# A change to a kernel

A Trainium2 kernel in Tile. Each change is traced through the code before it is run; then its result is given, and at the end why.

## The inputs

From the reference program:

~~~python
kernel_name = 'mk_conv_attn_hybrid_d2_conv_nchw96_e6d9df'
~~~

The reference program's inputs, by name, type and shape:

~~~text
x: float32 [8, 96, 64, 64]
L0_conv_norm_w: float32 [96]
L0_conv_norm_b: float32 [96]
L0_conv_in_proj_w: float32 [384, 96]
L0_conv_in_proj_b: float32 [384]
L0_conv_conv_w: float32 [192, 1, 3, 3]
L0_conv_conv_b: float32 [192]
L0_conv_x_proj_w: float32 [4, 38, 192]
L0_conv_dt_proj_w: float32 [4, 192, 6]
L0_conv_dt_proj_b: float32 [4, 192]
L0_conv_A_log: float32 [4, 192, 16]
L0_conv_Ds: float32 [4, 192]
L0_conv_out_norm_w: float32 [192]
L0_conv_out_norm_b: float32 [192]
L0_conv_out_proj_w: float32 [96, 192]
L0_conv_out_proj_b: float32 [96]
L1_attn_Wqkv: float32 [96, 288]
L1_attn_bqkv: float32 [288]
L1_attn_Wff: float32 [96, 96]
L1_attn_bff: float32 [96]
L1_ffn_W1: float32 [384, 96]
L1_ffn_b1: float32 [384]
L1_ffn_W2: float32 [96, 384]
L1_ffn_b2: float32 [96]
~~~

## The kernel

This version passes the check below. Parts that the changes do not touch are left out, as marked.

~~~python
from contextlib import ExitStack
import numpy as np
import concourse.bass as bass
import concourse.tile as tile
from concourse import mybir
from concourse._compat import with_exitstack
from concourse.masks import make_identity
F32 = mybir.dt.float32
F16 = mybir.dt.float16
BF16 = mybir.dt.bfloat16
F8 = mybir.dt.float8e5
AF = mybir.ActivationFunctionType
ALU = mybir.AluOpType
PSUM = bass.MemoryType.PSUM
DRAM = bass.MemoryType.DRAM
DIM = 96
DI = 192
NS = 16
RK = 6
KD = 4
HH = 64
L = HH * HH
F = 512
# ... lines 24 to 30 stand in the diff
    nc = tc.nc
    x, out = a["x"], a["out"]
    npair = x.shape[0] // 2
    const = ctx.enter_context(tc.tile_pool(name="const", bufs=1))
    dram = ctx.enter_context(tc.tile_pool(name="scratch", bufs=2, space=DRAM))
    def load(name, shape, dtype=F32, part=None):
        t = const.tile(shape, dtype, name=f"c_{name}")
        nc.sync.dma_start(t if part is None else t[part], a[name])
        return t
    nc.scalar.preload_act_table_set(LOGEXP)
    ident = const.tile([128, 128], F32, name="ident")
    make_identity(nc, ident)
    eps5 = const.tile([128, 1], F32, name="eps5")
    nc.vector.memset(eps5, 1e-5)
    gmat = load("gmat", [DIM, DIM])
# ... lines 46 to 75 stand in the diff
    b2q = const.tile([DIM, 1], F32, name="b2q")
    with tc.tile_pool(name="wprep", bufs=1) as wp:
        w1 = wp.tile([DIM, HID], F32, name="w1")
        nc.sync.dma_start(w1, a["w1T"])
        nc.vector.tensor_copy(w1q, w1, saturate=False)
        w2 = wp.tile([128, 3, DIM], F32, name="w2")
        nc.sync.dma_start(w2, a["w2T"])
        nc.vector.tensor_copy(w2q, w2, saturate=False)
        b1 = wp.tile([128, 3], F32, name="b1")
        nc.sync.dma_start(b1, a["b1"])
        b18 = wp.tile([128, 3], F8, name="b18")
        nc.vector.tensor_copy(b18, b1, saturate=False)
        nc.vector.tensor_copy(b1q, b18)
        b2 = wp.tile([DIM, 1], F32, name="b2")
        nc.sync.dma_start(b2, a["b2"])
        b28 = wp.tile([DIM, 1], F8, name="b28")
        nc.vector.tensor_copy(b28, b2, saturate=False)
        nc.vector.tensor_copy(b2q, b28)
    def half(T):
        return 1 if T == 2 else 0
    def front(pair, xi, zs, ybuf):
        with ExitStack() as st:
            p1 = st.enter_context(tc.tile_pool(name="p1", bufs=1))
            tmp = st.enter_context(tc.tile_pool(name="p1t", bufs=2))
            ps = st.enter_context(tc.tile_pool(name="p1ps", bufs=4, space=PSUM))
            diag = p1.tile([128, 2, 9, 128], F32, name="diag")
            for j in range(2):
                for t in range(9):
                    nc.vector.tensor_scalar(
                        diag[:, j, t, :], ident, convw[:, j, t : t + 1], None, ALU.mult
                    )
            pad = [t.rearrange("p (h w) -> p h w", w=HH + 2) for t in ybuf]
            for t in ybuf:
                nc.gpsimd.memset(t, 0.0)
            xts = []
            for b in range(2):
                xt = p1.tile([DIM, L], F32, name="xt", bufs=2)
# ... lines 113 to 115 left out
                for c in range(NCH):
                    nc.vector.bn_stats(bst[:, c, :], xt[:, bass.ts(c, F)])
                mv = tmp.tile([DIM, 2], F32, name="mv")
                nc.vector.bn_aggr(mv, bst.rearrange("p c s -> p (c s)"))
                gps = ps.tile([128, F], F32, name="gps", tag="ps")
                nc.tensor.matmul(gps[:DIM, 0:1], gmat, mv[:, 0:1], start=True, stop=True)
                gm = tmp.tile([DIM, 1], F32, name="gm")
                nc.vector.tensor_copy(gm, gps[:DIM, 0:1])
                gd = tmp.tile([DIM, 1], F32, name="gd")
                nc.vector.tensor_tensor(gd, mv[:, 0:1], gm, ALU.subtract)
                gv = tmp.tile([DIM, 1], F32, name="gv")
                nc.vector.scalar_tensor_tensor(gv, gd, gd, mv[:, 1:2], ALU.mult, ALU.add)
                vps = ps.tile([128, F], F32, name="vps", tag="ps")
                nc.tensor.matmul(vps[:DIM, 0:1], gmat, gv, start=True, stop=True)
                gr = tmp.tile([DIM, 1], F32, name="gr")
                nc.scalar.activation(gr, vps[:DIM, 0:1], AF.Ln, bias=eps5[:DIM])
                nc.scalar.activation(gr, gr, AF.Exp, scale=-0.5)
                nc.vector.tensor_scalar(xt, xt, gm, gr, ALU.subtract, ALU.mult)
                for c in range(NCH):
                    cs = bass.ts(c, F)
                    cps = ps.tile([128, F], F32, name="cps", tag="ps")
                    nc.tensor.matmul(cps[:DIM], c96, xt[:, cs], start=True, stop=True)
                    sq = tmp.tile([DIM, F], F32, name="sq")
                    nc.scalar.activation(sq, cps[:DIM], AF.Square)
                    vp = ps.tile([128, F], F32, name="vp", tag="ps")
                    nc.tensor.matmul(vp[:DIM], j96, sq, start=True, stop=True)
                    rs = tmp.tile([DIM, F], F32, name="rs")
                    nc.scalar.activation(rs, vp[:DIM], AF.Ln, bias=eps5[:DIM])
                    nc.scalar.activation(rs, rs, AF.Exp, scale=-0.5)
                    nc.vector.tensor_tensor(xt[:, cs], cps[:DIM], rs, ALU.mult)
                    nc.vector.tensor_scalar(xt[:, cs], xt[:, cs], nw, nb, ALU.mult, ALU.add)
            for b in range(2):
                xt = xts[b]
                lo = slice(64 * b, 64 * b + 64)
# ... lines 150 to 184 stand in the diff
                    pc = ps.tile([128, F], F32, name="pc", tag="ps")
                    for t in range(9):
                        dy, dx = divmod(t, 3)
                        nc.tensor.matmul(
                            pc, diag[:, half(T), t, :],
# ... lines 190 to 393 stand in the diff
            big = st.enter_context(tc.tile_pool(name="tb", bufs=1))
            tmp = st.enter_context(tc.tile_pool(name="tt", bufs=3))
            ps = st.enter_context(tc.tile_pool(name="tps", bufs=6, space=PSUM))
            psm = st.enter_context(tc.tile_pool(name="tpm", bufs=1, space=PSUM))
            def bank(name):
                return ps.tile([128, F], F32, name=name, tag="ps")
            def norm(src, dst, **kw):
                cp = bank("ncp")
                nc.tensor.matmul(cp[:DIM], c96, src, start=True, stop=True)
                sq = tmp.tile([DIM, F], F32, name="nsq")
                nc.scalar.activation(sq, cp[:DIM], AF.Square)
                vp = bank("nvp")
                nc.tensor.matmul(vp[:DIM], j96, sq, start=True, stop=True)
                rs = tmp.tile([DIM, F], F32, name="nrs")
                nc.scalar.activation(rs, vp[:DIM], AF.Ln, bias=eps5[:DIM])
                nc.scalar.activation(rs, rs, AF.Exp, scale=-0.5)
                nc.vector.tensor_tensor(dst, cp[:DIM], rs, ALU.mult, **kw)
            tn = [big.tile([DIM + 1, L], F32, name=f"tn{b}") for b in range(2)]
            for b in range(2):
                nc.gpsimd.memset(tn[b][DIM : DIM + 1], 1.0)
            pm = [psm.tile([128, F], F32, name=f"pm{b}", tag=f"pm{b}") for b in range(2)]
            nblk = L // 128
            for c in range(NCH):
                for b in range(2):
                    norm(t1[b][:, bass.ts(c, F)], tn[b][0:DIM, bass.ts(c, F)])
                for b in range(2):
                    for i in range(2 * c, 2 * c + 2):
                        pk = bank("pk")
                        for j in range(2):
                            nc.tensor.matmul(
                                pk[:, j * 2 * DIM : (j + 1) * 2 * DIM],
                                tn[b][:, bass.ts(2 * i + j, 128)], wkv, start=True, stop=True,
# ... lines 426 to 451 left out
            def ffn(b, c):
                cs = bass.ts(c, F)
                pa = bank("pa")
                nc.tensor.matmul(pa[:DIM], hm[b], tn[b][:, cs], start=True, stop=True)
                t2 = tmp.tile([DIM, F], F32, name="t2")
                nc.vector.tensor_tensor(t2, t1[b][:, cs], pa[:DIM], ALU.add)
                tq = tmp.tile([DIM, F], F8, name="tq")
                norm(t2, tq, saturate=False)
                yield
                hq = tmp.tile([128, 3, F], F8, name="hq")
                for m in range(3):
                    p1 = bank("pf1")
                    nc.tensor.matmul(p1, w1q[:, bass.ts(m, 128)], tq, start=True, stop=True)
                    h16 = tmp.tile([128, F], F16, name="h16")
                    nc.scalar.activation(h16, p1, AF.Copy)
                    nc.vector.tensor_scalar(h16, h16, b1q[:, m : m + 1], 0.0, ALU.add, ALU.max)
                    nc.vector.tensor_copy(hq[:, m], h16, saturate=False)
                yield
                p2 = bank("pf2")
                for m in range(3):
                    nc.tensor.matmul(
                        p2[:DIM], w2q[:, m], hq[:, m], start=(m == 0), stop=(m == 2)
                    )
                y16 = tmp.tile([DIM, F], F16, name="y16")
                nc.scalar.activation(y16, p2[:DIM], AF.Copy)
                nc.vector.tensor_scalar(y16, y16, b2q, None, ALU.add)
                ot = tmp.tile([DIM, F], F32, name="ot")
                nc.gpsimd.tensor_tensor(ot, t2, y16, ALU.add)
                nc.sync.dma_start(out[2 * pair + b, :, cs], ot)
            going = []
            work = [(b, c) for c in range(NCH) for b in range(2)]
            for i in range(len(work) + 2):
                if i < len(work):
# ... lines 485 to 504 stand in the diff
        return np.ascontiguousarray(
            np.stack([v[:128], np.concatenate([v[128:], v[128:]])], axis=1)
        )
    d = {}
    x = np.asarray(i["x"], f)
    d["x"] = np.ascontiguousarray(x.reshape(x.shape[0], DIM, L))
    d["nw"] = np.asarray(i["L0_conv_norm_w"], f).reshape(DIM, 1)
# ... lines 512 to 548 stand in the diff
    waug = np.concatenate([wqkv, bqkv[None]], axis=0)
    d["wkv"] = np.ascontiguousarray(waug[:, DIM:])
    d["wqT"] = np.ascontiguousarray(waug[:, :DIM].T)
    d["wff"] = np.asarray(i["L1_attn_Wff"], f)
    d["bff"] = np.asarray(i["L1_attn_bff"], f).reshape(1, DIM)
    d["w1T"] = np.ascontiguousarray(np.asarray(i["L1_ffn_W1"], f).T)
    d["b1"] = np.ascontiguousarray(np.asarray(i["L1_ffn_b1"], f).reshape(3, 128).T)
    d["w2T"] = np.ascontiguousarray(
        np.asarray(i["L1_ffn_W2"], f).T.reshape(3, 128, DIM).transpose(1, 0, 2)
    )
    d["b2"] = np.asarray(i["L1_ffn_b2"], f).reshape(DIM, 1)
    e = np.arange(DIM)
    d["gmat"] = ((e[:, None] // 3 == e[None] // 3) / 3.0).astype(f)
# ... lines 562 to 585 stand in the diff
    import concourse.tile as _tile
    from concourse import mybir as _mybir
    from concourse.bass_utils import run_bass_kernel_spmd as _run
    arrays = {f"in_{n}_dram": v for n, v in _lay_out(inputs).items()}
    shape = tuple(inputs["x"].shape)
    nc = _bacc.Bacc("TRN2", target_bir_lowering=False, num_devices=1)
    aps = {}
    for n, v in arrays.items():
        t = nc.dram_tensor(n, v.shape, _mybir.dt.from_np(v.dtype), kind="ExternalInput")
        aps[n[3:-5]] = t.ap()
    o = nc.dram_tensor("out_0_dram", (shape[0], DIM, L), F32, kind="ExternalOutput")
    aps["out"] = o.ap()
    with _tile.TileContext(nc) as tc:
        vss_attn_ffn(tc, aps)
    r = _run(nc, [arrays], core_ids=[0])
    return r.results[0]["out_0_dram"].reshape(shape)
~~~

## The check

Each version is built for the chip and then run in the instruction-level simulator with its race detector on. The run must end, and the outputs must be finite and agree with the reference within bounds. A version can fail by a data race, a semaphore race, a deadlock, NaN or inf, wrong values, a read of memory that it has not written, or a refusal by the build. The simulator fills memory that was never written with NaN and refuses most reads of bytes that still belong to an earlier tile. Tile gives a tile its slot at its first write; tiles of one tag take their slots in the order in which the code first writes them, while other ready work may be reordered; a deadlock over slots is found when the kernel is built. The race detector takes semaphore waits and drains, with what follows from them, as order. Queue order serves between TensorE's matmuls and transposes, except in the row-tile case below; on another engine it does not order a compute instruction's write after an earlier compute instruction's read, whatever the distance. It also counts as data races, when nothing orders them, two engines on one PSUM bank and 32-partition quadrant, reads included; two matmuls from different row tiles of one tiling mode into one bank and quadrant; and two Pool instructions in which different Q7 cores both read or both write the same 16 partitions, the cores being counted from each operand's start partition. A wait on an engine's compute instruction covers its earlier compute instructions. Most reads of SBUF or PSUM bytes last written under another tensor's name are refused, padding included.

## Change 1, to the kernel above

~~~diff
--- before.py
+++ after.py
@@ -24,7 +24,13 @@
 NCH = L // F
 ROWS = F // HH
 HID = 384
-HG = 4
+TC = 128
+NT = L // TC
+NR = 4
+NI = 12
+SEG = TC + 1
+W6 = 6 * SEG
+HQ = TC // 4
 LOGEXP = "natural_log_exp_and_others"
 @with_exitstack
 def vss_attn_ffn(ctx: ExitStack, tc: tile.TileContext, a: dict):
@@ -46,30 +52,40 @@
     c96 = load("c96", [DIM, DIM])
     j96 = load("j96", [DIM, DIM])
     hmask = load("hmask", [DIM, DIM])
-    c192 = load("c192", [128, 6, 128])
-    j192 = load("j192", [128, 6, 128])
-    sel = load("sel", [128, 3, NS, 128], BF16)
+    c192 = load("c192", [DIM, 2, DIM])
+    j192 = load("j192", [DIM, DIM])
     nw = load("nw", [DIM, 1])
     nb = load("nb", [DIM, 1])
     winT = load("winT", [DIM, 2 * DI])
-    inb = load("inb", [128, 2, 2])
+    inb = load("inb", [128, 2])
+    inz = load("inz", [DIM, 2])
     convw = load("convw", [128, 2, 9])
     convb = load("convb", [128, 2])
     dtb = load("dtb", [128, KD, 2])
-    ds = load("ds", [128, 2, KD])
-    onw = load("onw", [128, 2])
-    onb = load("onb", [128, 2])
-    woT = load("woT", [128, 2, DIM])
+    xw = load("xw", [128, KD, 3, 76])
+    dtw = const.tile([128, KD, 3, 128], F32, name="dtw")
+    nc.sync.dma_start(dtw[64:76], a["dtw"])
+    ds = load("ds", [DIM, 2, KD])
+    onw = load("onw", [DIM, 2])
+    onb = load("onb", [DIM, 2])
+    woT = load("woT", [DIM, 2, DIM])
     outb = load("outb", [DIM, 1])
     wkv = load("wkv", [DIM + 1, 2 * DIM])
     wqT = load("wqT", [DIM, DIM + 1])
     wff = load("wff", [DIM, DIM])
     bff = load("bff", [DIM + 1, DIM], part=slice(DIM, DIM + 1))
-    amat = load("alog", [128, KD, 2, NS])
-    nc.scalar.activation(amat, amat, AF.Exp)
-    nc.vector.tensor_scalar(amat, amat, -1.0, None, ALU.mult)
-    dsum = const.tile([128, 2], F32, name="dsum")
+    dsum = const.tile([DIM, 2], F32, name="dsum")
     nc.vector.tensor_reduce(dsum, ds, mybir.AxisListType.X, ALU.add)
+    awd = dram.tile([KD, 128, NI * 128], F32, name="awd", bufs=1)
+    with tc.tile_pool(name="aprep", bufs=2) as wp:
+        amask = wp.tile([128, NI * 128], F32, name="amask", bufs=1)
+        nc.sync.dma_start(amask, a["amask"])
+        for k in range(KD):
+            aw = wp.tile([128, NI * 128], F32, name="awp")
+            nc.sync.dma_start(aw, a["alog"][k])
+            nc.scalar.activation(aw, aw, AF.Exp)
+            nc.vector.tensor_tensor(aw, aw, amask, ALU.mult)
+            nc.sync.dma_start(awd[k], aw)
     w1q = const.tile([DIM, HID], F8, name="w1q")
     w2q = const.tile([128, 3, DIM], F8, name="w2q")
     b1q = const.tile([128, 3], F32, name="b1q")
@@ -150,35 +166,31 @@
                 for c in range(NCH):
                     cs = bass.ts(c, F)
                     r0 = c * ROWS
-                    for j in range(2):
-                        pm = ps.tile([128, F], F32, name="pm", tag="ps")
+                    pm = ps.tile([128, F], F32, name="pm", tag="ps")
+                    nc.tensor.matmul(pm, winT[:, 0:128], xt[:, cs], start=True, stop=True)
+                    pl = ps.tile([128, F], F32, name="pl", tag="ps")
+                    nc.tensor.matmul(pl[lo], winT[:, 128:DI], xt[:, cs], start=True, stop=True)
+                    nc.scalar.activation(
+                        pad[b][:, r0 + 1 : r0 + 1 + ROWS, 1 : HH + 1],
+                        pm.rearrange("p (h w) -> p h w", w=HH),
+                        AF.Identity, bias=inb[:, 0:1],
+                    )
+                    nc.scalar.activation(
+                        pad[2][lo, r0 + 1 : r0 + 1 + ROWS, 1 : HH + 1],
+                        pl[lo].rearrange("p (h w) -> p h w", w=HH),
+                        AF.Identity, bias=inb[lo, 1:2],
+                    )
+                    zt = tmp.tile([DIM, 2, F], F32, name="zt")
+                    for g in range(2):
+                        pz = ps.tile([128, F], F32, name="pz", tag="ps")
                         nc.tensor.matmul(
-                            pm, winT[:, j * DI : j * DI + 128], xt[:, cs], start=True, stop=True
-                        )
-                        pl = ps.tile([128, F], F32, name="pl", tag="ps")
-                        nc.tensor.matmul(
-                            pl[lo], winT[:, j * DI + 128 : (j + 1) * DI], xt[:, cs],
+                            pz[:DIM], winT[:, DI + g * DIM : DI + (g + 1) * DIM], xt[:, cs],
                             start=True, stop=True,
                         )
-                        if j == 0:
-                            nc.scalar.activation(
-                                pad[b][:, r0 + 1 : r0 + 1 + ROWS, 1 : HH + 1],
-                                pm.rearrange("p (h w) -> p h w", w=HH),
-                                AF.Identity, bias=inb[:, 0, 0:1],
-                            )
-                            nc.scalar.activation(
-                                pad[2][lo, r0 + 1 : r0 + 1 + ROWS, 1 : HH + 1],
-                                pl[lo].rearrange("p (h w) -> p h w", w=HH),
-                                AF.Identity, bias=inb[lo, 0, 1:2],
-                            )
-                        else:
-                            zt = tmp.tile([128, 2, F], F32, name="zt")
-                            nc.scalar.activation(zt[:, 0], pm, AF.Silu, bias=inb[:, 1, 0:1])
-                            nc.scalar.activation(
-                                zt[lo, 1], pl[lo], AF.Silu, bias=inb[lo, 1, 1:2]
-                            )
-                            nc.sync.dma_start(zs[b, :, cs], zt[:, 0])
-                            nc.sync.dma_start(zs[2, lo, cs], zt[lo, 1])
+                        nc.scalar.activation(
+                            zt[:, g], pz[:DIM], AF.Silu, bias=inz[:, g : g + 1]
+                        )
+                    nc.sync.dma_start(zs[b, :, :, cs].rearrange("g p l -> p g l"), zt)
             for T in range(3):
                 for c in range(NCH):
                     r0 = c * ROWS
@@ -190,204 +202,309 @@
                             pad[T][:, r0 + dy : r0 + dy + ROWS, dx : dx + HH],
                             start=(t == 0), stop=(t == 8),
                         )
-                    silu = nc.scalar.activation(
+                    nc.scalar.activation(
                         xi[T][:, bass.ts(c, F)], pc, AF.Silu, bias=convb[:, half(T) : half(T) + 1]
                     )
-            with tc.issue_after(silu.ins):
-                nc.scalar.preload_act_table_set(LOGEXP)
-    def scan(xi, y):
+    def spread(dst, T, src):
+        if T < 2:
+            nc.sync.dma_start(dst(DI * T, 128), src)
+        else:
+            for b in range(2):
+                nc.sync.dma_start(dst(DI * b + 128, 64), src[64 * b : 64 * b + 64])
+    def prepare(xi, us, dl, du, bs, cs_):
         with ExitStack() as st:
-            wk = st.enter_context(tc.tile_pool(name="wk", bufs=2))
-            pr = st.enter_context(tc.tile_pool(name="pr", bufs=1))
-            wt = st.enter_context(tc.tile_pool(name="wt", bufs=3))
-            psb = st.enter_context(tc.tile_pool(name="psb", bufs=3, space=PSUM))
-            psc = st.enter_context(tc.tile_pool(name="psc", bufs=2, space=PSUM))
-            psy = st.enter_context(tc.tile_pool(name="psy", bufs=2, space=PSUM))
-            psm = st.enter_context(tc.tile_pool(name="psm", bufs=1, space=PSUM))
-            def view(t, k, c):
-                if k % 2 == 0:
-                    return t[:, bass.ts(c, F)].rearrange("p (h w) -> p h w", w=HH)
-                return t.rearrange("p (h w) -> p w h", w=HH)[:, bass.ts(c, ROWS), :]
-            def rows(t):
-                return t.rearrange("p (h w) -> p h w", w=HH)
+            tmp = st.enter_context(tc.tile_pool(name="p2", bufs=3))
+            ps = st.enter_context(tc.tile_pool(name="p2ps", bufs=3, space=PSUM))
+            pd = st.enter_context(tc.tile_pool(name="p2pd", bufs=4, space=PSUM))
+            for T in range(3):
+                spread(lambda o, n: us[o : o + n], T, xi[T])
+            dlv = dl.rearrange("k c s r i t -> k c (s r i) t")
+            duv = du.rearrange("k c s r i t -> k c (s r i) t")
+            for o in range(2):
+                for c in range(NCH):
+                    cs = bass.ts(c, F)
+                    if o == 0:
+                        u = [t[:, cs] for t in xi]
+                    else:
+                        u = []
+                        for T in range(3):
+                            ut = tmp.tile([128, F], F32, name=f"u{T}", bufs=2)
+                            nc.gpsimd.tensor_copy(
+                                ut.rearrange("p (w h) -> p w h", h=HH),
+                                xi[T].rearrange("p (h w) -> p w h", w=HH)[:, bass.ts(c, ROWS), :],
+                            )
+                            u.append(ut)
+                    for k in (o, o + 2):
+                        pt = ps.tile([128, F], F32, name="pt")
+                        for T in range(3):
+                            nc.tensor.matmul(
+                                pt[:76], xw[:, k, T], u[T], start=(T == 0), stop=(T == 2)
+                            )
+                        S = tmp.tile([128, F], F32, name="S")
+                        nc.scalar.activation(S[:76], pt[:76], AF.Copy)
+                        nc.sync.dma_start(bs[k, :, cs], S[0:32])
+                        nc.sync.dma_start(cs_[k, :, cs], S[32:64])
+                        for T in range(3):
+                            pq = pd.tile([128, F], F32, name="pq")
+                            nc.tensor.matmul(
+                                pq, dtw[64:76, k, T], S[64:76], start=True, stop=True
+                            )
+                            d = tmp.tile([128, F], F32, name="delta")
+                            nc.scalar.activation(
+                                d, pq, AF.Softplus, bias=dtb[:, k, half(T) : half(T) + 1]
+                            )
+                            q = tmp.tile([128, F], F32, name="du")
+                            nc.vector.tensor_tensor(q, d, u[T], ALU.mult)
+                            j = slice(c * F // TC, (c + 1) * F // TC)
+                            for v, t in ((dlv, d), (duv, q)):
+                                spread(
+                                    lambda o, n: v[k, j, o : o + n].rearrange("j p t -> p j t"),
+                                    T, t.rearrange("p (j t) -> p j t", t=TC),
+                                )
+            nc.scalar.preload_act_table_set(LOGEXP)
+    def scan(dl, du, bs, cs_, ys):
+        with ExitStack() as st:
+            st.enter_context(tc.manual_schedule())
+            one = st.enter_context(tc.tile_pool(name="s1", bufs=1))
+            wk = st.enter_context(tc.tile_pool(name="s2", bufs=2))
+            ring = st.enter_context(tc.tile_pool(name="s4", bufs=4))
+            pp = st.enter_context(tc.tile_pool(name="sps", bufs=1, space=PSUM))
+            da = [pp.tile([128, 2 * F], F32, name=f"da{i}") for i in range(3)]
+            yp = [pp.tile([128, F], F32, name=f"yp{i}") for i in range(2)]
+            cw = [one.tile([128, 8, TC], F32, name=f"cw{i}") for i in range(3)]
+            for t in da + yp:
+                nc.vector.memset(t, 0.0)
+            for t in cw:
+                nc.vector.memset(t, 0.0)
             steps = []
             for k in range(KD):
-                order = range(NCH) if k < 2 else range(NCH - 1, -1, -1)
+                order = range(NT) if k < 2 else range(NT - 1, -1, -1)
                 steps += [(k, c, i == 0) for i, c in enumerate(order)]
-            xw, dtw, S, dts, delta, du = {}, {}, {}, {}, {}, {}
-            def weights(k):
-                xw[k] = wk.tile([128, 2, 3, 128], F32, name="xw")
-                nc.sync.dma_start(xw[k], a["xw"][k])
-                dtw[k] = wk.tile([128, 3, 128], F32, name="dtw")
-                nc.sync.dma_start(dtw[k][32:44], a["dtw"][k])
-            def project(s, g):
+            N = len(steps)
+            aw, dm, bt, dut, dbu, hs, yev = {}, {}, {}, {}, {}, {}, {}
+            def load(s):
+                if s >= N:
+                    return
+                k, c, first = steps[s]
+                ts = bass.ts(c, TC)
+                if first:
+                    aw[k] = wk.tile([128, NI, 128], F32, name="aw")
+                    nc.sync.dma_start(aw[k], awd[k].rearrange("p (i m) -> p i m", m=128))
+                dm[s] = wk.tile([128, 3, TC], F32, name="dm")
+                nc.sync.dma_start(dm[s].rearrange("p e t -> p (e t)"), dl[k, c].rearrange("s r (q e) t -> q (s r) (e t)", q=4))
+                bt[s] = wk.tile([128, TC], F32, name="bt")
+                for b in range(2):
+                    nc.sync.dma_start(
+                        bt[s][64 * b : 64 * b + 64],
+                        bs[k, NS * b : NS * b + NS, ts].unsqueeze(0).to_broadcast([4, NS, TC]),
+                    )
+                for m in range(8):
+                    b = m // 4
+                    nc.sync.dma_start(
+                        cw[s % 3][NS * m : NS * m + NS, m, :], cs_[k, NS * b : NS * b + NS, ts]
+                    )
+            def fetch(g):
+                if g >= 4 * N:
+                    return
+                k, c, _ = steps[g // 4]
+                dut[g] = ring.tile([128, NI, TC], F32, name="dut")
+                nc.sync.dma_start(
+                    dut[g],
+                    du[k, c, :, g % 4].rearrange("s i t -> s (i t)").unsqueeze(1)
+                    .to_broadcast([8, NS, NI * TC]),
+                )
+            def segs(t, back):
+                o = 1 if back else 0
+                return t[:, o : o + NI * SEG].rearrange("p (i u) -> p i u", u=SEG)
+            def times(t):
+                return t[:, 0 : NI * SEG].rearrange("p (i u) -> p i u", u=SEG)[:, :, 1:]
+            def drive(g):
+                if g >= 4 * N:
+                    return
+                s, r = divmod(g, 4)
+                k, c, first = steps[s]
+                back = k >= 2
+                t = wk.tile([128, NI * SEG + 1], F32, name="dbu")
+                start = segs(t, back)[:, :, TC if back else 0]
+                if first:
+                    nc.gpsimd.memset(start, 0.0)
+                else:
+                    nc.gpsimd.tensor_copy(
+                        start, times(hs[s - 1][:, :, r])[:, :, 0 if back else TC - 1]
+                    )
+                nc.gpsimd.tensor_tensor(
+                    times(t), dut.pop(g),
+                    bt[s].unsqueeze(1).to_broadcast([128, NI, TC]), ALU.mult,
+                )
+                dbu[g] = t
+            def decay(p):
+                if p >= 8 * N:
+                    return
+                s, v = divmod(p, 8)
+                r, hf = divmod(v, 2)
+                k = steps[s][0]
+                t = da[p % 3]
+                mm = {}
+                for e, x0, x1 in (
+                    (0, 0, TC), (4, 0, TC), (1, 0, TC), (5, 0, TC), (2, 0, TC),
+                    (3, F - 3 * SEG - 1, TC), (3, 0, F - 3 * SEG - 1),
+                ):
+                    q, ii = divmod(6 * hf + e, 3)
+                    lo = e * SEG + 1
+                    mm[e] = nc.tensor.matmul(
+                        t[:, lo + x0 : lo + x1], aw[k][32 * q : 32 * q + 32, 4 * ii + r, :],
+                        dm[s][32 * q : 32 * q + 32, ii, x0:x1], start=True, stop=True,
+                    )
+                tc.add_manual_dep(
+                    mm[3].ins, mm[2].ins.name,
+                    mybir.DependencyInfo(
+                        mybir.DependencyClass.Sync, mybir.DependencyReason.DATA
+                    ),
+                    reason="two row tiles in one bank",
+                )
+                e = t[:, 0:W6].rearrange("p (i u) -> p i u", u=SEG)[:, :, 1:]
+                nc.scalar.activation(e, e, AF.Exp)
+            def run(p):
+                s, v = divmod(p, 8)
+                r, hf = divmod(v, 2)
+                if v == 0:
+                    hs[s] = wk.tile([128, NI * SEG + 1, NR], F32, name="h")
+                o = 1 if steps[s][0] >= 2 else 0
+                d = slice(None, None, -1) if o else slice(None)
+                w = slice(W6 * hf + o, W6 * hf + o + W6)
+                nc.vector.tensor_tensor_scan(
+                    hs[s][:, w, r][:, d], da[p % 3][:, o : o + W6][:, d],
+                    dbu[4 * s + r][:, w][:, d], 0.0, ALU.mult, ALU.add,
+                )
+            def sums(s, f):
+                if f == 0:
+                    yev[s] = wk.tile([128, HQ, 48], F32, name="yev")
+                h = hs[s][:, 1:, :].rearrange("p (i u) r -> p i u r", u=SEG)
+                y = yp[f % 2]
+                for j in range(8):
+                    for q in range(4):
+                        t = HQ * q + 8 * f + j
+                        nc.tensor.matmul(
+                            y[32 * q : 32 * q + 8, 48 * j : 48 * j + 48]
+                            .rearrange("p (r i) -> p i r", r=NR),
+                            cw[s % 3][:, :, t], h[:, :, t, :], start=True, stop=True,
+                        )
+                nc.scalar.activation(
+                    yev[s][:, 8 * f : 8 * f + 8, :].rearrange("p j e -> p (j e)"),
+                    y[:, 0 : 8 * 48], AF.Copy,
+                )
+            def store(s):
                 k, c, _ = steps[s]
-                if g == 0:
-                    S[s] = pr.tile([128, 2, F], BF16, name="S", bufs=2)
-                pt = psm.tile([128, F], F32, name="pt", tag="m")
-                for T in range(3):
-                    nc.tensor.matmul(
-                        pt, xw[k][:, g, T, :], view(xi[T], k, c), start=(T == 0), stop=(T == 2)
-                    )
-                Sg = S[s][:, g]
-                nc.scalar.activation(Sg, pt, AF.Copy)
-                R = pr.tile([128, F], F32, name="R")
-                nc.vector.tensor_tensor(R[64:128], pt[64:128], Sg[64:128], ALU.subtract)
-                if g == 0:
-                    dts[s] = pr.tile([128, F], F32, name="dts")
-                    nc.scalar.activation(dts[s][32:44], pt[32:44], AF.Copy)
-                nc.vector.tensor_copy(Sg[64:128], R[64:128])
-                nc.gpsimd.tensor_tensor(Sg[96:128], R[96:128], Sg[96:128], ALU.subtract)
-            def step_size(s, T):
-                k, c, _ = steps[s]
-                pt = psm.tile([128, F], F32, name="ptd", tag="m")
-                nc.tensor.matmul(
-                    pt, dtw[k][32:44, T, :], dts[s][32:44], start=True, stop=True
-                )
-                bias = dtb[:, k, half(T) : half(T) + 1]
-                r = pr.tile([128, F], F32, name="r")
-                nc.scalar.activation(r, pt, AF.Relu, bias=bias)
-                e = pr.tile([128, F], F32, name="e")
-                nc.scalar.activation(e, pt, AF.Abs, bias=bias)
-                nc.scalar.activation(e, e, AF.Exp, scale=-1.0)
-                u = pr.tile([128, F], F32, name="u")
-                nc.scalar.activation(u, e, AF.Identity, bias=1.0)
-                d = pr.tile([128, F], F32, name="delta", bufs=2)
-                nc.scalar.activation(d, u, AF.Ln)
-                nc.vector.scalar_tensor_tensor(u, u, -1.0, e, ALU.add, ALU.subtract)
-                nc.gpsimd.tensor_tensor(d, d, u, ALU.subtract)
-                nc.gpsimd.tensor_tensor(d, d, r, ALU.add)
-                q = pr.tile([128, F], F32, name="du", bufs=2)
-                nc.gpsimd.tensor_tensor(rows(q), rows(d), view(xi[T], k, c), ALU.mult)
-                delta[s, T], du[s, T] = d, q
-            def feed(s, T):
-                if s >= len(steps):
-                    return []
-                k, _, first = steps[s]
-                parts = []
-                if T == 0:
-                    if first:
-                        weights(k)
-                    parts += [lambda: project(s, 0), lambda: project(s, 1)]
-                return parts + [lambda: step_size(s, T)]
-            def unit_a(s, T, n):
-                k = steps[s][0]
-                pb = psb.tile([128, F], F32, name="pb")
-                nc.tensor.matmul(pb, sel[:, T, n, :], S[s][:, 0], start=True, stop=True)
-                pc = psc.tile([128, F], F32, name="pcc")
-                nc.tensor.matmul(pc, sel[:, T, n, :], S[s][:, 1], start=True, stop=True)
-                da = wt.tile([128, F], F32, name="da")
-                nc.scalar.activation(
-                    da, delta[s, T], AF.Exp, scale=amat[:, k, half(T), n : n + 1]
-                )
-                nc.vector.tensor_tensor(pb, pb, du[s, T], ALU.mult)
-                cc = wt.tile([128, F], F32, name="cc")
-                nc.scalar.activation(cc, pc, AF.Copy)
-                return pb, da, cc
-            state = {}
-            def unit_b(s, T, n, h, ab):
-                k, c, first = steps[s]
-                pb, da, cc = ab
-                d = slice(None) if k < 2 else slice(None, None, -1)
-                init = 0.0 if first else state[T][0][:, n : n + 1]
-                hs = h[:, n % HG]
-                nc.vector.tensor_tensor_scan(hs[:, d], da[:, d], pb[:, d], init, ALU.mult, ALU.add)
-                hc = wt.tile([128, F], F32, name="hc")
-                nc.gpsimd.tensor_tensor(hc, hs, cc, ALU.mult)
-                if n % HG == HG - 1:
-                    last = F - 1 if k < 2 else 0
-                    nc.scalar.copy(state[T][1][:, n - HG + 1 : n + 1], h[:, :, last])
-                return hc
-            def unit_c(s, T, n, py, hc):
-                k, c, _ = steps[s]
-                nc.tensor.matmul(py, ident, hc, start=(n == 0), stop=(n == NS - 1))
-                if n < NS - 1:
-                    return
-                yv = view(y[T], k, c)
-                if k == 0:
-                    nc.vector.scalar_tensor_tensor(
-                        yv, view(xi[T], k, c), dsum[:, half(T) : half(T) + 1], rows(py),
-                        ALU.mult, ALU.add,
-                    )
-                else:
-                    nc.vector.tensor_tensor(yv, yv, rows(py), ALU.add)
-            units = [(s, T, n) for s in range(len(steps)) for T in range(3) for n in range(NS)]
-            hold_a, hold_b, hold_h, hold_y = {}, {}, {}, {}
-            for part in feed(0, 0):
-                part()
-            todo = []
-            for i in range(len(units) + 3):
-                if i < len(units):
-                    s, T, n = units[i]
-                    if n == 0:
-                        assert not todo
-                        todo = feed(s, T + 1) if T < 2 else feed(s + 1, 0)
-                    if todo and n % 4 == 1:
-                        todo.pop(0)()
-                    hold_a[i] = unit_a(s, T, n)
-                if 0 <= i - 1 < len(units):
-                    s, T, n = units[i - 1]
-                    if n == 0:
-                        old = state[T][1] if not steps[s][2] else None
-                        state[T] = (old, pr.tile([128, NS], F32, name=f"st{T}", bufs=2))
-                    if n % HG == 0:
-                        hold_h = wt.tile([128, HG, F], F32, name="h", bufs=2)
-                    hold_b[i - 1] = unit_b(s, T, n, hold_h, hold_a.pop(i - 1))
-                if 0 <= i - 3 < len(units):
-                    s, T, n = units[i - 3]
-                    if n == 0:
-                        hold_y = psy.tile([128, F], F32, name="py")
-                    unit_c(s, T, n, hold_y, hold_b.pop(i - 3))
-    def back(pair, y, zs, t1):
+                for q in range(4):
+                    t0 = c * TC + q * HQ
+                    nc.sync.dma_start(ys[k, :, t0 : t0 + HQ, :], yev[s][32 * q : 32 * q + 8])
+            load(0)
+            load(1)
+            for g in range(3):
+                fetch(g)
+            drive(0)
+            decay(0)
+            decay(1)
+            for s in range(N + 1):
+                for v in range(8):
+                    p = 8 * s + v
+                    if s < N:
+                        if v % 2 == 0:
+                            fetch(p // 2 + 3)
+                            drive(p // 2 + 1)
+                        decay(p + 2)
+                        run(p)
+                    if s > 0:
+                        if v in (1, 2, 4, 5):
+                            sums(s - 1, (1, 2, 4, 5).index(v))
+                        if v == 6:
+                            store(s - 1)
+                    if v == 1 and 0 < s < N:
+                        load(s + 1)
+    def back(pair, ys, us, zs, t1):
         with ExitStack() as st:
             tmp = st.enter_context(tc.tile_pool(name="bk", bufs=2))
-            psy = st.enter_context(tc.tile_pool(name="bky", bufs=4, space=PSUM))
+            psy = st.enter_context(tc.tile_pool(name="bky", bufs=2, space=PSUM))
+            psc = st.enter_context(tc.tile_pool(name="bkc", bufs=2, space=PSUM))
             psv = st.enter_context(tc.tile_pool(name="bkv", bufs=2, space=PSUM))
             pso = st.enter_context(tc.tile_pool(name="bko", bufs=2, space=PSUM))
-            def mix(m, srcs, T, ps):
-                use = {0: ((0, 0), (1, 2)), 1: ((0, 1), (2, 2)), 2: ((3, 0), (4, 1), (5, 2))}[T]
-                for i, (w, t) in enumerate(use):
-                    nc.tensor.matmul(
-                        ps, m[:, w, :], srcs[t], start=(i == 0), stop=(i == len(use) - 1)
-                    )
             for c in range(NCH):
                 cs = bass.ts(c, F)
-                zt = tmp.tile([128, 3, F], F32, name="z3")
-                nc.sync.dma_start(zt, zs[:, :, cs].rearrange("t p l -> p t l"))
-                xr = tmp.tile([DIM, 2, F], F32, name="xr")
-                nc.sync.dma_start(
-                    xr, x[2 * pair : 2 * pair + 2, :, cs].rearrange("b p l -> p b l")
-                )
-                yc, sq = [], []
-                for T in range(3):
-                    p = psy.tile([128, F], F32, name="yc")
-                    mix(c192, [y[t][:, cs] for t in range(3)], T, p)
-                    q = tmp.tile([128, F], F32, name=f"sq{T}")
-                    nc.scalar.activation(q, p, AF.Square)
-                    yc.append(p)
-                    sq.append(q)
-                g = []
-                for T in range(3):
+                for b in range(2):
+                    zt = tmp.tile([DIM, 2, F], F32, name="z3")
+                    nc.sync.dma_start(zt, zs[b, :, :, cs].rearrange("g p l -> p g l"))
+                    ut = tmp.tile([DIM, 2, F], F32, name="ut")
+                    nc.sync.dma_start(
+                        ut,
+                        us[DI * b : DI * b + DI, cs].rearrange("(g p) l -> p g l", p=DIM),
+                    )
+                    xr = tmp.tile([DIM, F], F32, name="xr")
+                    nc.sync.dma_start(xr, x[2 * pair + b, :, cs])
+                    yk = tmp.tile([128, KD, 4, DI], F32, name="yk")
+                    for k in range(KD):
+                        for e in range(4):
+                            v = ys[k, 4 * b + e]
+                            yd = yk[:, k, :, 48 * e : 48 * e + 48]
+                            if k % 2 == 0:
+                                nc.sync.dma_start(
+                                    yd, v[cs].rearrange("(p j) e -> p j e", j=4)
+                                )
+                            else:
+                                v = v.rearrange("(w g j) e -> w g j e", w=HH, j=4)
+                                for g in range(2):
+                                    nc.sync.dma_start(
+                                        yd[64 * g : 64 * g + 64], v[:, 2 * c + g]
+                                    )
+                    yt = tmp.tile([DIM, 2, F], F32, name="yt")
+                    for g in range(2):
+                        py = psy.tile([128, F], F32, name="py")
+                        for k in range(KD):
+                            for j in range(4):
+                                if k % 2 == 0:
+                                    o = py[:DIM].rearrange("p (n j) -> p n j", j=4)[:, :, j]
+                                else:
+                                    o = py[:DIM].rearrange("p (g j w) -> p g j w", g=2, j=4)[
+                                        :, :, j
+                                    ]
+                                nc.tensor.matmul(
+                                    o, yk[:, k, j, g * DIM : (g + 1) * DIM], ident,
+                                    start=(k == 0), stop=(k == KD - 1),
+                                )
+                        nc.vector.scalar_tensor_tensor(
+                            yt[:, g], ut[:, g], dsum[:, g : g + 1], py[:DIM], ALU.mult, ALU.add
+                        )
+                    yc = []
+                    sq = tmp.tile([DIM, 2, F], F32, name="sq")
+                    for g in range(2):
+                        p = psc.tile([128, F], F32, name="yc")
+                        for i in range(2):
+                            nc.tensor.matmul(
+                                p[:DIM], c192[:, i ^ g], yt[:, i], start=(i == 0), stop=(i == 1)
+                            )
+                        nc.scalar.activation(sq[:, g], p[:DIM], AF.Square)
+                        yc.append(p)
                     pv = psv.tile([128, F], F32, name="yv")
-                    mix(j192, sq, T, pv)
-                    rs = tmp.tile([128, F], F32, name="yrs")
-                    nc.scalar.activation(rs, pv, AF.Ln, bias=eps5)
+                    for g in range(2):
+                        nc.tensor.matmul(
+                            pv[:DIM], j192, sq[:, g], start=(g == 0), stop=(g == 1)
+                        )
+                    rs = tmp.tile([DIM, F], F32, name="yrs")
+                    nc.scalar.activation(rs, pv[:DIM], AF.Ln, bias=eps5[:DIM])
                     nc.scalar.activation(rs, rs, AF.Exp, scale=-0.5)
-                    gt = tmp.tile([128, F], F32, name=f"g{T}")
-                    nc.vector.tensor_tensor(gt, yc[T], rs, ALU.mult)
-                    j = half(T)
-                    nc.vector.tensor_scalar(
-                        gt, gt, onw[:, j : j + 1], onb[:, j : j + 1], ALU.mult, ALU.add
-                    )
-                    nc.gpsimd.tensor_tensor(gt, gt, zt[:, T], ALU.mult)
-                    g.append(gt)
-                for b in range(2):
-                    lo = slice(64 * b, 64 * b + 64)
                     po = pso.tile([128, F], F32, name="po")
-                    nc.tensor.matmul(po[:DIM], woT[:, 0], g[b], start=True, stop=False)
-                    nc.tensor.matmul(po[:DIM], woT[lo, 1], g[2][lo], start=False, stop=True)
+                    for g in range(2):
+                        gt = tmp.tile([DIM, F], F32, name=f"g{g}")
+                        nc.vector.scalar_tensor_tensor(
+                            gt, yc[g][:DIM], onw[:, g : g + 1], rs, ALU.mult, ALU.mult
+                        )
+                        nc.vector.scalar_tensor_tensor(
+                            gt, gt, onb[:, g : g + 1], zt[:, g], ALU.add, ALU.mult
+                        )
+                        nc.tensor.matmul(
+                            po[:DIM], woT[:, g], gt, start=(g == 0), stop=(g == 1)
+                        )
                     nc.vector.scalar_tensor_tensor(
-                        t1[b][:, cs], po[:DIM], outb, xr[:, b], ALU.add, ALU.add
+                        t1[b][:, cs], po[:DIM], outb, xr, ALU.add, ALU.add
                     )
     def tail(pair, t1):
         with ExitStack() as st:
@@ -485,20 +602,25 @@
                     going.append(ffn(*work[i]))
                 going = [g for g in going if next(g, 0) is None]
     for pair in range(npair):
-        zs = dram.tile([3, 128, L], F32, name="zs")
-        with tc.tile_pool(name="yp", bufs=1) as yp:
-            ybuf = [yp.tile([128, (HH + 2) ** 2], F32, name=f"y{T}") for T in range(3)]
-            y = [t[:, :L] for t in ybuf]
-            with tc.tile_pool(name="xip", bufs=1) as xp:
-                xi = [xp.tile([128, L], F32, name=f"xi{T}") for T in range(3)]
+        zs = dram.tile([2, 2, DIM, L], F32, name="zs")
+        us = dram.tile([2 * DI, L], F32, name="us")
+        dl = dram.tile([KD, NT, 8, NR, NI, TC], F32, name="dl")
+        du = dram.tile([KD, NT, 8, NR, NI, TC], F32, name="du")
+        bs = dram.tile([KD, 2 * NS, L], F32, name="bs")
+        cs_ = dram.tile([KD, 2 * NS, L], F32, name="cs")
+        ys = dram.tile([KD, 8, L, 48], F32, name="ys")
+        with tc.tile_pool(name="xip", bufs=1) as xp:
+            xi = [xp.tile([128, L], F32, name=f"xi{T}") for T in range(3)]
+            with tc.tile_pool(name="yp", bufs=1) as yp:
+                ybuf = [yp.tile([128, (HH + 2) ** 2], F32, name=f"y{T}") for T in range(3)]
                 front(pair, xi, zs, ybuf)
-                scan(xi, y)
-            with tc.tile_pool(name="t1p", bufs=1) as tp:
-                t1 = [tp.tile([DIM, L], F32, name=f"t1_{b}") for b in range(2)]
-                back(pair, y, zs, t1)
-                tail(pair, t1)
+            prepare(xi, us, dl, du, bs, cs_)
+        scan(dl, du, bs, cs_, ys)
+        with tc.tile_pool(name="t1p", bufs=1) as tp:
+            t1 = [tp.tile([DIM, L], F32, name=f"t1_{b}") for b in range(2)]
+            back(pair, ys, us, zs, t1)
+            tail(pair, t1)
 def _lay_out(i):
-    import ml_dtypes
     f = np.float32
     def two(v):
         v = np.asarray(v, f)
@@ -512,37 +634,43 @@
     d["nb"] = np.asarray(i["L0_conv_norm_b"], f).reshape(DIM, 1)
     d["winT"] = np.ascontiguousarray(np.asarray(i["L0_conv_in_proj_w"], f).T)
     inb = np.asarray(i["L0_conv_in_proj_b"], f)
-    d["inb"] = np.ascontiguousarray(np.stack([two(inb[:DI]), two(inb[DI:])], axis=1))
+    def cut(v):
+        v = np.asarray(v, f)
+        return np.ascontiguousarray(np.stack([v[:DIM], v[DIM:]], axis=1))
+    d["inb"], d["inz"] = two(inb[:DI]), cut(inb[DI:])
     d["convw"] = two(np.asarray(i["L0_conv_conv_w"], f).reshape(DI, 9))
     d["convb"] = two(i["L0_conv_conv_b"])
     xp = np.asarray(i["L0_conv_x_proj_w"], f)
     wd = xp[:, :RK].transpose(0, 2, 1)
     wb = xp[:, RK : RK + NS].transpose(0, 2, 1)
     wc = xp[:, RK + NS :].transpose(0, 2, 1)
-    xw = np.zeros((KD, 128, 2, 3, 128), f)
-    dtw = np.zeros((KD, 12, 3, 128), f)
+    xw = np.zeros((128, KD, 3, 76), f)
+    dtw = np.zeros((12, KD, 3, 128), f)
     dpw = np.asarray(i["L0_conv_dt_proj_w"], f).transpose(0, 2, 1)
     places = [(0, 0, slice(0, 128), slice(0, 128)), (1, 1, slice(0, 128), slice(0, 128)),
               (2, 0, slice(0, 64), slice(128, 192)), (2, 1, slice(64, 128), slice(128, 192))]
     for T, b, rows, ch in places:
-        for base in (0, 64, 96):
-            o = base + NS * b
-            xw[:, rows, 0, T, o : o + NS] = wb[:, ch]
-            xw[:, rows, 1, T, o : o + NS] = wc[:, ch]
-        o = 32 + RK * b
-        xw[:, rows, 0, T, o : o + RK] = wd[:, ch]
-        dtw[:, RK * b : RK * (b + 1), T, rows] = dpw[:, :, ch]
+        for w, o in ((wb, NS * b), (wc, 32 + NS * b), (wd, 64 + RK * b)):
+            xw[rows, :, T, o : o + w.shape[2]] = w[:, ch].transpose(1, 0, 2)
+        dtw[RK * b : RK * (b + 1), :, T, rows] = dpw[:, :, ch].transpose(1, 0, 2)
     d["xw"], d["dtw"] = xw, dtw
     d["dtb"] = np.ascontiguousarray(
         two(np.asarray(i["L0_conv_dt_proj_b"], f).T).transpose(0, 2, 1)
     )
-    d["ds"] = two(np.asarray(i["L0_conv_Ds"], f).T)
-    d["alog"] = np.ascontiguousarray(
-        two(np.asarray(i["L0_conv_A_log"], f).transpose(1, 0, 2)).transpose(0, 2, 1, 3)
-    )
-    d["onw"] = two(i["L0_conv_out_norm_w"])
-    d["onb"] = two(i["L0_conv_out_norm_b"])
-    d["woT"] = two(np.asarray(i["L0_conv_out_proj_w"], f).T)
+    d["ds"] = cut(np.asarray(i["L0_conv_Ds"], f).T)
+    al = np.asarray(i["L0_conv_A_log"], f).reshape(KD, 4, NR, 4, 3, NS)
+    alog = np.zeros((KD, 4, 2, 4, NR, 3, NR, 2, 4, NS), f)
+    amask = np.zeros((4, 2, 4, NR, 3, NR, 2, 4, NS), f)
+    for r in range(NR):
+        for b in range(2):
+            for s in range(4):
+                alog[:, :, b, s, r, :, r, b, s, :] = al[:, s, r]
+                amask[:, b, s, r, :, r, b, s, :] = -1.0
+    d["alog"] = alog.reshape(KD, 128, NI * 128)
+    d["amask"] = amask.reshape(128, NI * 128)
+    d["onw"] = cut(i["L0_conv_out_norm_w"])
+    d["onb"] = cut(i["L0_conv_out_norm_b"])
+    d["woT"] = cut(np.asarray(i["L0_conv_out_proj_w"], f).T)
     d["outb"] = np.asarray(i["L0_conv_out_proj_b"], f).reshape(DIM, 1)
     wqkv = np.asarray(i["L1_attn_Wqkv"], f)
     bqkv = np.asarray(i["L1_attn_bqkv"], f)
@@ -562,24 +690,10 @@
     d["j96"] = np.full((DIM, DIM), 1.0 / DIM, f)
     d["c96"] = (np.eye(DIM) - 1.0 / DIM).astype(f)
     d["hmask"] = ((e[:, None] // 16 == e[None] // 16) * 16.0**-0.5).astype(f)
-    p = np.arange(128)
-    one = np.ones((128, 128))
-    h0, h1 = (p < 64) * 1.0, (p >= 64) * 1.0
-    j192 = np.stack(
-        [one, h0[:, None] * one, h1[:, None] * one, one * h0[None], one * h1[None],
-         np.outer(h0, h0) + np.outer(h1, h1)], axis=1) / DI
-    eye = np.eye(128)
-    same = np.stack([eye, 0 * eye, 0 * eye, 0 * eye, 0 * eye, eye], axis=1)
-    d["j192"] = np.ascontiguousarray(j192.astype(f))
-    d["c192"] = np.ascontiguousarray((same - j192).astype(f))
-    sel = np.zeros((128, 3, NS, 128), f)
-    for n in range(NS):
-        for base in (0, 64, 96):
-            sel[base + n, 0, n, :] = 1.0
-            sel[base + NS + n, 1, n, :] = 1.0
-            sel[base + n, 2, n, :64] = 1.0
-            sel[base + NS + n, 2, n, 64:] = 1.0
-    d["sel"] = sel.astype(ml_dtypes.bfloat16)
+    d["j192"] = np.full((DIM, DIM), 1.0 / DI, f)
+    d["c192"] = np.ascontiguousarray(
+        np.stack([np.eye(DIM) - 1.0 / DI, np.full((DIM, DIM), -1.0 / DI)], axis=1).astype(f)
+    )
     return d
 def kernel(**inputs):
     import concourse.bacc as _bacc
~~~

### Trace

1. The hunks, in order.
   - Constants: `HG` goes; `TC=128`, `NT=32`, `NR=4`, `NI=12`, `SEG=129`, `W6=774`, `HQ=32` come in.
   - Loads: `c192`, `j192`, `inb`, `ds`, `onw`, `onb`, `woT` are reshaped; `inz`, `xw`, `dtw[64:76]` are new; an `aprep` pool fills DRAM `awd`.
   - `front`: z becomes two 96-row groups `pz`/`zt`; the preload after Silu goes.
   - `prepare`: new, PSUM pools of 3 and 4 banks; writes `us`, `dl`, `du`, `bs`, `cs_`.
   - `scan`: rewritten under `manual_schedule`, with `da` (3 x 2 banks), `yp` (2 banks), `cw`, `aw`, `dm`, `bt`, `dut`, `dbu`, `h`, `yev`.
   - `back`: rewritten per image; `py`, `yc`, `yv`, `po`, 2 banks each.
   - Driver and `_lay_out`: new scratch tensors and matching host layouts.

2. Space. PSUM: `prepare` 3+4=7 banks, `scan` 6+2=8, `back` 2+2+2+2=8, all within 8. SBUF in `scan`: `cw` 12288 B; twice (6144+1536+512+6196+24784+6144)=90632 B; `dut` 4 x 6144=24576 B; about 127 KB plus constants. `front` holds 49152+52272+9216+32768 B plus roughly 17 KB of temporaries and the constants. Neither is near 208 KiB.

3. Host layouts. Channel d = 48s+12r+3q+ii by `reshape(KD, 4, NR, 4, 3, NS)`. `alog` rows are (q,b,s,r') and columns (ii,r,b,s,n). `aw[k][32*q : 32*q+32, 4*ii + r, :]` therefore picks -exp(A) only where r'=r; `amask` is zero elsewhere, so the 1 from Exp of 0 is removed. `dl` read as `"s r (q e) t -> q (s r) (e t)"` puts (q,s,r) on partitions, the same order. It agrees.

4. `prepare`. `pt[:76]` holds B in 0:32, C in 32:64, dt in 64:76. `S[:76]` is written before `S[64:76]` is read, and `dtw[64:76]` is loaded by name. `spread` writes rows 0:128 and 192:320 for T=0,1 and 128:192, 320:384 for T=2, so 384 rows are covered. For odd k, `ut` is filled as (w h), which matches the old `view`. Whether `AF.Softplus` is built and simulated is not shown by the printed lines; the Trainium skill does not list it among its examples.

5. `decay` row tiles. With hf=0, e=0..2 use q=0 and e=3..5 use q=1. Column starts are 1,130,259,388,517,646. Segment 3 crosses column 512 at x=124, and `F - 3 * SEG - 1` = 512-387-1 = 124, so the split is exact. Bank 0 takes q=0 for e=0,1,2 and q=1 for the head of e=3. Do two row tiles meet there? The last `mm[3]` is the head, and the manual `Sync` edge ties it to `mm[2]`, which is issued after e=0 and e=1. Bank 1 takes q=1 only. This closes if the edge becomes a wait, as its class says.

6. Separators. `da` is memset over 1024 columns; the matmuls never write columns 0,129,...,774 and Exp skips them through `[:, :, 1:]`. A `start=True` clears bits, not data, so zeros stay. Forward the scan starts on column 0 with `dbu` holding the initial state; backward it begins at column 774, and `segs(t, True)[:, :, TC]` is indexed at TC=128, giving 1+129i+128=129(i+1). It agrees.

7. Slots in `scan`. At p=0: `fetch(3)`, `drive(1)`, `decay(2)`, `run(0)`. `dut` has four slots; `fetch(4)` at p=2 reuses the one `drive(0)` read. `dbu[g+1]` takes the slot of g-1, whose last read was `run(p-1)`. `da[(p+2)%3]` was last read by `run(p-1)`. `h` for s is first written at 8s, after `sums(s-2,3)` at v=5 of step s-1. `load(s+1)` at v=1 reuses `dm[s-1]`, whose last decay was issued at v=5 of s-1. `cw[(s+1)%3]` was last used for s-2. At s=N only sums and store run. No cycle appears.

8. `drive` for g=4s runs at v=6 of s-1 and reads h of r=0, complete since v=1. For r=3 it runs at v=4 of s. Ordered and written.

9. `sums`. The time is 32q+8f+j, with f and j covering 0..31 in each q. Each matmul has `start=True, stop=True` and nothing accumulates, so a cleared bank does no harm. Full-row operands with outputs at 32q are column tiles of one row span. The eviction reads all 128 partitions; the memset of `yp` covers rows 8..31 of each quadrant.

10. `back`, data placement. For k even, partition p and slot j hold time 512c+4p+j, written to columns 4p+j. For k odd, partition 64g+w holds h=8c+4g+j, written to columns 256g+64j+w. Both land on the right pixels.

11. `back`, flags. Each matmul into `py` has
    `start=(k == 0), stop=(k == KD - 1)`
    inside `for j in range(4)`. So k=0 issues four matmuls with start, each on a quarter of the columns of one bank. Does a later start harm an earlier quarter? The Trainium skill's PSUM page says the first-matmul flag clears the written bits of the entire 2 KiB bank on the quadrants written, while leaving the data.
    - k=0, j=0: bits set on columns 0,4,8,...
    - k=0, j=1: all cleared, bits set on 1,5,9,...
    - after k=0, j=3: bits set only on 3,7,...,511; the other 384 columns hold data with clear bits.
    - k=1, j=0, start false: columns 0..63 and 256..319. Column 3 accumulates; columns 0,1,2 are overwritten, losing the k=0 value.
    - k=1, j=1..3 do the same for the rest. All bits are then set, and k=2, k=3 add properly.

12. Could the k=0 value survive otherwise? The k=0 matmuls are issued first in the code and share the TensorE queue with k=1; no memset seeds `py`, and nothing re-adds k=0. If a schedule reordered them, a start would still clear its neighbours' bits. Three of every four pixels therefore lack direction 0's scan output before `yt` adds `ut * dsum`. All values are finite and written, so nothing stops the run.

13. Rest of `back`. `c192[:, i ^ g]` gives the diagonal block for i=g and -1/192 otherwise. `pv`, `po` and `yc` use one start at the first full-width matmul, so they are sound. Each DVE operation has at most one PSUM input: `py`, `yc[g]` or `po`.

14. Weighing. The ordering, slots and layouts of `scan` close. The certain fault is the four starts in one bank of `py`, which drop the first direction on 384 of 512 columns in every chunk and both groups. The normalisation and output projection then carry a finite error into `t1` and the result. Less certain are the builder's acceptance of Softplus and of the differently shaped DMA sides. The forecast is wrong values.

Verdict before the run: it gives wrong values (chance of passing: 8 in 100).

### Result

The version failed with a data race.

~~~text
PsumBankConflict: PSUM bank conflict (core 0): PE WRITE(da0_2111) and the earlier PE WRITE(da0_2111) both use PSUM bank 0, partitions 0-31, and nothing orders them: the earlier instruction is PE instruction #513 and engine PE is only synchronized with PE instructions through #508. PSUM collision: two Tensor Engine matmuls from different row tiles (stationary operands at SBUF partitions 0 and 32, tiling mode 32x128) write the same PSUM bank quadrant (partitions 0-127 and 0-127) without ordering. The PE array runs different row tiles of one tiling mode concurrently; on trn2 this is NRT error 1004 (PSUM_COLLISION) at 4 or more fp32 columns per matmul and silently wrong sums at 1-2 columns.
Prior Instruction I-2168 :  PE Matmult out=[dt.float32@da0_2111_set+259:[[1024, 128], [1, 128]]] in=[dt.float32@dm_2129_set+256:[[384, 32], [1, 128]], dt.float32@aw_2127_set+1024:[[1536, 32], [1, 128]]] start_tensor_calc=True stop_tensor_calc=True tile_size=(32, 128) tile_position=(0, 0) 
Current Instruction I-2170 :  PE Matmult out=[dt.float32@da0_2111_set+388:[[1024, 128], [1, 124]]] in=[dt.float32@dm_2129_set+12288:[[384, 32], [1, 124]], dt.float32@aw_2127_set+49152:[[1536, 32], [1, 128]]] start_tensor_calc=True stop_tensor_calc=True tile_size=(32, 128) tile_position=(32, 0)  update:S[PE_49]+=7
~~~

## Trying a fix

The message names two unordered matmuls into bank 0 of `da0`. I-2168, #513, is e=2 (q=0, column 259); I-2170 is the 124-column head of e=3 (q=1, column 388). The printed `front` and `prepare` issue 36+64+216+192 = 508 matmuls, so "through #508" means that nothing in `decay(0)` is waited for, and I-2170 itself carries `+=7`. The added `tc.add_manual_dep` therefore gave no wait between TensorE instructions; step 5 relied on it. A repair must keep each bank to one q: starting the strip at `F - 3 * SEG` = 125 puts segment 3 at column 512, without a split or an edge. No other printed bank shares row tiles within a group. Separately, step 11's `py` fault holds; its start flag is mended too.

~~~diff
--- before.py
+++ after.py
@@ -345,23 +345,13 @@
                 k = steps[s][0]
                 t = da[p % 3]
-                mm = {}
-                for e, x0, x1 in (
-                    (0, 0, TC), (4, 0, TC), (1, 0, TC), (5, 0, TC), (2, 0, TC),
-                    (3, F - 3 * SEG - 1, TC), (3, 0, F - 3 * SEG - 1),
-                ):
+                base = F - 3 * SEG
+                for e in (0, 4, 1, 5, 2, 3):
                     q, ii = divmod(6 * hf + e, 3)
-                    lo = e * SEG + 1
-                    mm[e] = nc.tensor.matmul(
-                        t[:, lo + x0 : lo + x1], aw[k][32 * q : 32 * q + 32, 4 * ii + r, :],
-                        dm[s][32 * q : 32 * q + 32, ii, x0:x1], start=True, stop=True,
-                    )
-                tc.add_manual_dep(
-                    mm[3].ins, mm[2].ins.name,
-                    mybir.DependencyInfo(
-                        mybir.DependencyClass.Sync, mybir.DependencyReason.DATA
-                    ),
-                    reason="two row tiles in one bank",
-                )
-                e = t[:, 0:W6].rearrange("p (i u) -> p i u", u=SEG)[:, :, 1:]
+                    lo = base + e * SEG + 1
+                    nc.tensor.matmul(
+                        t[:, lo : lo + TC], aw[k][32 * q : 32 * q + 32, 4 * ii + r, :],
+                        dm[s][32 * q : 32 * q + 32, ii, :], start=True, stop=True,
+                    )
+                e = t[:, base : base + W6].rearrange("p (i u) -> p i u", u=SEG)[:, :, 1:]
                 nc.scalar.activation(e, e, AF.Exp)
             def run(p):
@@ -373,6 +363,7 @@
                 d = slice(None, None, -1) if o else slice(None)
                 w = slice(W6 * hf + o, W6 * hf + o + W6)
+                a0 = F - 3 * SEG + o
                 nc.vector.tensor_tensor_scan(
-                    hs[s][:, w, r][:, d], da[p % 3][:, o : o + W6][:, d],
+                    hs[s][:, w, r][:, d], da[p % 3][:, a0 : a0 + W6][:, d],
                     dbu[4 * s + r][:, w][:, d], 0.0, ALU.mult, ALU.add,
                 )
@@ -469,5 +460,5 @@
                                 nc.tensor.matmul(
                                     o, yk[:, k, j, g * DIM : (g + 1) * DIM], ident,
-                                    start=(k == 0), stop=(k == KD - 1),
+                                    start=(k == 0 and j == 0), stop=(k == KD - 1),
                                 )
                         nc.vector.scalar_tensor_tensor(
~~~

Segments 0 to 2 now fill columns 125 to 511 and segments 3 to 5 columns 512 to 898, so each bank gets one row tile; the next use of the tile waits for its scan. The backward window ends at column 899, inside the 1024 zeroed ones. In `py` a single start leaves clear bits for the other three quarters to overwrite. The risk left is a fault in the sums, the DMA views or `back`, which the stopped run never reached. Chance of passing: 77 in 100.

The patched version stopped with an error in the simulator.

~~~text
RuntimeError: I-32286: start=False matmul into py_32272 outside an open accumulation group in that PSUM bank (none started, already stopped, or the data belongs to another group): missing start=True?
~~~

### A second try, on top of the first

The first fault is gone: the run went through the scan and stopped in `back`, in the `py` group that the first try also changed. That patch fell short. It gave the bank one start but left `stop=(k == KD - 1)` inside `for j in range(4)`, which is four stops. If the first matmul is I-32273, right after the number in `py_32272`, I-32286 is offset 13, which is k=3, j=1. I-32285, k=3, j=0, then carried a stop, so the group counts as "already stopped" for the next matmul; matmuls at k=0, j=1 to 3, also without a start, were accepted. The four quarters form one group in one bank, so the repair has to supply one stop, on the last of the 16 matmuls. The other printed groups pair one start with one stop.

~~~diff
--- before.py
+++ after.py
@@ -460,5 +460,6 @@
                                 nc.tensor.matmul(
                                     o, yk[:, k, j, g * DIM : (g + 1) * DIM], ident,
-                                    start=(k == 0 and j == 0), stop=(k == KD - 1),
+                                    start=(k == 0 and j == 0),
+                                    stop=(k == KD - 1 and j == 3),
                                 )
                         nc.vector.scalar_tensor_tensor(
~~~

Each `py` group now opens at k=0, j=0 and closes at k=3, j=3. The other k=0 quarters find clear bits and overwrite, and k=1 to 3 add on columns that are all set. The stop has no effect on the sums. The scan has already run without a race. The remaining risk is a value error in the scan or in `back`, or a late refusal in the tail, none of which the stopped run could show. Chance of passing: 86 in 100.

The patched version passed the check.

The pass confirms the 125-column shift and the single start and stop for `py`. The patched version was not run on a chip. The shift cures the race: each bank of `da` gets one row tile per `decay`, with no added order. It gives up only the split of segment 3 and the manual edge. The first try said that a repair must keep each bank to one q; that is too strict, since a real wait between the two row tiles would also have ordered them. The original four starts in `py` never reached a run of their own, so their loss of values is not shown by one.

## Why change 1 failed

The deciding rule stands in the message and on the Trainium skill's PSUM page: different row tiles of one tiling mode must not write one bank and quadrant unordered. Before the change each PSUM tile in `scan` was filled from a single row tile: `dtw[k][32:44, T, :]` alone filled the tile `ptd`, and `pt`, which shares its slot through `tag="m"`, is a separate tile. Why the manual edge gave no wait is not printed; likely Tile leaves two TensorE instructions to queue order. A chip would be harmed too: the skill's page measured error 1004 at four or more columns.

For `py` two rules apply. By the same page a start clears the written bits of the whole bank on the quadrants it writes, so quarters of one bank whose sums are still open share one start. The run adds the simulator's rule that a matmul without a start needs an open group in its bank, so they share one last stop as well. That second rule is the simulator's: the page measured no effect of the stop flag on hardware.

The trace in hindsight. Step 5 found the exact pair and then closed it with "This closes if the edge becomes a wait, as its class says". That condition was never tested, and step 14 nevertheless counted the ordering as closed. The printed code gives only an edge inside one queue, with no instruction on another engine between e=2 and the head. The check's statement that queue order serves TensorE "except in the row-tile case below" made an actual wait or an explicit drain indispensable for this pair, so the class name alone could not carry the step.

The loss of values in steps 11 and 12 holds by the skill's zero-region rule: with `start=(k == 0)` inside the j loop, 384 of 512 columns lose direction 0. The run stopped earlier at the race, so those wrong values were never seen. Step 12's "so nothing stops the run" is false: the race stopped it. The patched version lacks this fault, since `start=(k == 0 and j == 0)` is true only for the first matmul. Step 11 quoted `stop=(k == KD - 1)` beside the start and did not ask what four stops in one bank do; the first try kept them and was refused. The byte sums of step 2 and the slot trips of step 7 recount correctly.

To carry over. When matmuls from different row tiles are packed into one PSUM tile, list bank and row tile for each, and do not accept a manual dependency between two TensorE instructions as order unless a real wait is shown to result. When several parts of one bank and quadrant are accumulated by interleaved matmuls, give them one start, on the first matmul, and one stop, on the last. Where one matmul alone fills each part of a bank, as in `sums`, the parts may each have their own start and stop, since nothing is added to any of them later.
